# A change to a kernel

A Trainium2 kernel in raw Bass. Each change is traced through the code before it is run; then its result is given, and at the end why.

## The kernel

This version passes the check below. Parts that the changes do not touch are left out, as marked.

~~~python
import concourse.bass as bass
from concourse import mybir
from contextlib import ExitStack
F32 = mybir.dt.float32
F32R = mybir.dt.float32r
BF16 = mybir.dt.bfloat16
I32 = mybir.dt.int32
U32 = mybir.dt.uint32
ALU = mybir.AluOpType
ACT = mybir.ActivationFunctionType
AX = mybir.AxisListType
P = 128
BATCHES, SEQ, D = 128, 64, 128
HEADS, HD = 16, 8
EXPERTS, INNER, TOP_K = 8, 512, 2
TOKENS = BATCHES * SEQ
CAPACITY = -(-TOKENS * 5 // (EXPERTS * 4))
TILES = TOKENS // P
G = 4
CHUNKS = TILES // G
TOK = G * P
SLOTS = EXPERTS * CAPACITY
SLOT_TILES = CAPACITY // P
ROW_GATE, ROW_TOKEN, ROW = D, D + EXPERTS, D + EXPERTS + 8
PARTS = ROW // 16
NO_SLOT = 16384
LN_EPS, L2_EPS = 1e-5, 1e-12
RING = 6
ROWS_RING = 8
PLACES_RING = 4
IT = INNER // P
UNITS = [(0, 1), (1, 1)] + [(c, 2) for c in range(2, CHUNKS, 2)]
LAST = len(UNITS) - 1
DUO = 2 * G
UNASKED = SLOT_TILES * EXPERTS // TOP_K * 9 // 8
POOL_SUMS = (2, 3)
PAIR = 2
GROUPS = SLOT_TILES // PAIR
ALL_GROUPS = EXPERTS * GROUPS
PG = PAIR * P
STEPS = range(-1, CHUNKS + 3)
def valid(chunk):
    return 0 <= chunk < CHUNKS
def after(engine, sem, number):
    if number >= 0:
        engine.wait_ge(sem, number + 1)
def unit_of(chunk):
    return chunk if chunk < 2 else chunk // 2 + 1
def scatters(u):
    return UNITS[u][1] * G * TOP_K
def unasked(u):
    return min(max(UNASKED - UNITS[u][0] * G, 0) * TOP_K, scatters(u))
def may_be_full(u):
    return unasked(u) < scatters(u)
def first_half(s):
    return next((u for u, (first, number) in enumerate(UNITS) if first + number + 1 == s), None)
def second_half(s):
    return first_half(s - 1)
def tiles(u):
    first, number = UNITS[u]
    return slice(first % 2 * G, first % 2 * G + number * G)
class Local:
    def __init__(self, engine, sem):
        self.engine, self.sem, self.count, self.named = engine, sem, 0, {}
    def add(self, instruction, name=None):
        instruction.then_inc(self.sem, 1)
        self.count += 1
        self.named[name] = self.count
    def wait(self, name=None):
        self.engine.wait_ge(self.sem, self.named[name] if name else self.count)
def build(nc, x, ctx_t, wq_t, bq, wkv_t, bkv, wr_t, br, w_in, w_out, out, slots):
    with ExitStack() as stack:
        def sb(name, shape, dt=F32):
            return stack.enter_context(nc.sbuf_tensor(name, shape, dt))
        def sem(name):
            return stack.enter_context(nc.semaphore(name))
# ... lines 77 to 91 left out
        before = sb("before", [P, P], BF16)
# ... lines 93 to 142 left out
        wo_lo = sb("wo_lo", [P, 2, IT * D], F32R)
        xg = sb("xg", [P, 2, SLOT_TILES, ROW])
        gate = sb("gate", [P, 2, SLOT_TILES])
        filled = sb("filled", [P, EXPERTS, SLOT_TILES], U32)
        token = sb("token", [P, EXPERTS, SLOT_TILES], I32)
        xgt_hi = sb("xgt_hi", [P, 2, PG], F32R)
        xgt_lo = sb("xgt_lo", [P, 2, PG], F32R)
        hid_hi = sb("hid_hi", [P, 2, IT * PG], F32R)
        hid_lo = sb("hid_lo", [P, 2, IT * PG], F32R)
        yt = sb("yt", [P, 2, PG])
        y_sb = sb("y_sb", [P, 2, SLOT_TILES, D])
        ps0, ps1, ps2, ps3 = [stack.enter_context(nc.psum_tensor(f"ps{i}", [P, 1024], F32)) for i in range(4)]
        ps_kv = ps0[:, :].rearrange("p (g a d) -> p g a d", g=G, a=2)
        ps_state = ps1[:, :].rearrange("p (h g d) -> p h g d", h=2, g=G)
        ps_t, ps_q = ps2[:, 0:512], ps2[:, 512:1024]
        ps_o = ps3[:, 0:512].rearrange("p (g d) -> p g d", g=G)
        ps_logit = ps3[:, 512:512 + DUO * EXPERTS].rearrange("p (g e) -> p g e", g=DUO)
        ps_rank = ps3[:, 768:768 + DUO * EXPERTS].rearrange("p (g e) -> p g e", g=DUO)
        ps_last = ps3[:, 896:896 + EXPERTS]
        ps_count = ps3[:, 912:912 + EXPERTS]
        HALF = IT * PG // 2
        def output_at(i):
            return 0 if i == 1 else i - 2 if i > 2 else -1
        def turned(t):
            e, g = t // GROUPS, t % GROUPS
            u = e * (GROUPS + 1) + g + (g >= 2)
            return ps2[:, 512 * (u % 2):512 * (u % 2) + PG]
        def centred(e):
            return (ps0, ps1, ps2)[min(e, 2)][:, 0:INNER]
# ... lines 172 to 200 left out
        wi_centred, weights_high, weights_low = map(sem, ("wi_centred", "weights_high", "weights_low"))
        gates_made = sem("gates_made")
        rows_added = [sem(f"rows_added{b}") for b in range(2)]
        group_turned, xgt_high, xgt_low, up_done, hid_high, hid_low = map(
            sem, ("group_turned", "xgt_high", "xgt_low", "up_done", "hid_high", "hid_low"))
        yt_made, y_turned, down_done, y_made = map(sem, ("yt_made", "y_turned", "down_done", "y_made"))
        up_half, high_half, low_half = map(sem, ("up_half", "high_half", "low_half"))
        x_q = x.rearrange("(q p k g) d -> q p k g d", p=P, k=2, g=G)
        out_q = out[0:TOKENS, :].rearrange("(q p k g) r -> q p k g r", p=P, k=2, g=G)
        out_parts = out.rearrange("n (q w) -> (n q) w", q=PARTS)
        slots_e = slots.rearrange("(e p j) r -> e p j r", e=EXPERTS, p=P)
        def norms_of(s):
            return slice(0 if valid(s + 1) else 1, 2 if valid(s - 2) else 1)
        block = stack.enter_context(nc.Block())
        @block.sync
        def _(sp):
            def load(u):
                first, number = UNITS[u]
                last, b = first + number - 1, first % RING
                if last >= RING:
                    after(sp, x1_made, last - RING)
                    after(sp, kv_projected, last - RING)
                if u > 0:
                    sp.dma_start(x_sb[:, b:b + number], x_q[first // 2][:, first % 2:first % 2 + number]) \
                        .then_inc(x_loaded[u], 16)
                sp.dma_start(ct_sb[:, b:b + number, :], ctx_t[:, first * TOK:(first + number) * TOK]
                             .rearrange("d (k t) -> d k t", k=number)).then_inc(ct_loaded[u], 16)
            def store(u):
                if u is None:
                    return
                first, number = UNITS[u]
                b = first % ROWS_RING
                after(sp, place_ready, u)
                sp.dma_start(out_q[first // 2][:, first % 2:first % 2 + number], rows[:, b:b + number]) \
                    .then_inc(x1_stored[u], 16)
            def load_weights(e):
                par = e % 2
                sp.dma_start(wi_sb[:, par, :], w_in[e]).then_inc(weights_loaded[par], 16)
                sp.dma_start(wo_sb[:, par, :].rearrange("p (t h) -> p t h", t=IT),
                             w_out[e].rearrange("p (t h) -> p t h", t=IT)).then_inc(weights_loaded[par], 16)
            def load_slots(e):
                par = e % 2
                sp.dma_start(xg[:, par, 0:PAIR, :], slots_e[e][:, 0:PAIR, :]).then_inc(xg_begun[par], 16)
                sp.dma_start(xg[:, par, PAIR:SLOT_TILES, :], slots_e[e][:, PAIR:SLOT_TILES, :]) \
                    .then_inc(xg_loaded[par], 16)
            sp.dma_start(bkv_sb[:, :], bkv.rearrange("(a d) -> a d", a=1).broadcast_to([P, 2 * D])) \
# ... lines 247 to 266 left out
            for e in range(2, EXPERTS):
                sp.wait_ge(weights_low, 2 * (e - 2) + 2)
                load_weights(e)
                after(sp, group_turned, (e - 2) * GROUPS + GROUPS - 1)
                after(sp, gates_made, e - 2)
                sp.wait_ge(rows_added[e % 2], 16 * SLOT_TILES * (e // 2))
                load_slots(e)
        @block.gpsimd
        def _(pool):
# ... lines 276 to 290 left out
            def sum_squares(s):
                squares = sq[:, :, :, :].rearrange("p g a (h i) -> p (g a h) i", i=HD)
                sums_of = ss[:, :, :, :].rearrange("p g a h -> p (g a h)")
                after(pool, kv_squared, s)
                order.add(pool.tensor_tensor(fours[:, :, :], squares[:, :, 0:4], squares[:, :, 4:8], ALU.add))
                order.wait()
                order.add(pool.tensor_tensor(twos[:, :, :], fours[:, :, 0:2], fours[:, :, 2:4], ALU.add))
                order.wait()
                after(pool, kv_rooted, s - 1)
                order.add(pool.tensor_tensor(sums_of, twos[:, :, 0], twos[:, :, 1], ALU.add))
                order.wait()
                pool.tensor_scalar(sums_of, sums_of, L2_EPS * L2_EPS, None, ALU.max).then_inc(norms_ready, 1)
# ... lines 303 to 310 left out
            order.add(pool.affine_select(out=ident[:, :], in_=ident[:, :], compare_op=ALU.not_equal, fill=1.0,
                                         base=0, pattern=[[-1, P]], channel_multiplier=1))
            pool.affine_select(out=centre[:, :], in_=centre[:, :], compare_op=ALU.not_equal, fill=1.0 - 1.0 / D,
                               base=0, pattern=[[-1, P]], channel_multiplier=1)
            order.add(pool.affine_select(out=head_mask[:, :], in_=head_mask[:, :], compare_op=ALU.is_ge, fill=0.0,
                                         base=0, pattern=[[-HD, HEADS], [0, HD]], channel_multiplier=1))
            order.wait()
            pool.affine_select(out=head_mask[:, :], in_=head_mask[:, :], compare_op=ALU.is_ge, fill=0.0,
                               base=HD - 1, pattern=[[HD, HEADS], [0, HD]], channel_multiplier=-1)
            pool.affine_select(out=before[:, :], in_=before[:, :], compare_op=ALU.is_gt, fill=0.0,
                               base=0, pattern=[[1, P]], channel_multiplier=-1)
            pool.drain().then_inc(consts_made, 2)
            pool.iota(iota8[:, :], pattern=[[1, EXPERTS]], base=0, channel_multiplier=0,
                      allow_small_or_imprecise_dtypes=True)
            pool.iota(slot_no[:, :], pattern=[[1, SLOT_TILES]], base=0, channel_multiplier=SLOT_TILES,
                      allow_small_or_imprecise_dtypes=True)
            pool.iota(token_no[:, :], pattern=[[DUO * P * PARTS, TILES // DUO], [PARTS, DUO]], base=0,
                      channel_multiplier=DUO * PARTS)
            pool.iota(token[:, :, :], pattern=[[0, EXPERTS], [0, SLOT_TILES]], base=TOKENS * PARTS,
                      channel_multiplier=PARTS)
            pool.memset(zeros[:, :], 0.0)
            pool.memset(rows[:, :, :, ROW_TOKEN + 1:ROW], 0.0)
            pool.drain().then_inc(pads_cleared, 1)
            split_biases()
            for s in POOL_SUMS:
                sum_squares(s)
            def keep_pace(u, pair):
                c = sum(UNITS[u]) + 1
                if pair == 1 and valid(c):
                    after(pool, x1_made, c)
                if pair == 2 and valid(c + 2):
                    after(pool, q_projected, c + 2)
                if pair == 3 and valid(c + 3):
                    after(pool, kv_projected, c + 3)
                if pair == 4 and valid(c + 1):
                    after(pool, attended, c + 1)
                if pair == 5 and valid(c + 2):
                    after(pool, state_summed, c + 2)
                if pair == 6:
                    if valid(c + 3):
                        after(pool, q_projected, c + 3)
                    elif valid(c + 1):
                        after(pool, x1_made, c + 1)
                if pair == 7:
                    if valid(c + 4):
                        after(pool, kv_projected, c + 4)
                    elif valid(c + 2):
                        after(pool, x1_made, c + 2)
            def scatter(u, begin, end):
                first, number = UNITS[u]
                for j in range(begin, end):
                    c = first + j // (G * TOP_K)
                    if j % 2 == 0:
                        keep_pace(u, j // 2)
                    pool.indirect_dma_start(
                        slots[:, :], bass.IndirectOffsetOnAxis(ap=place_no[:, u % PLACES_RING, j:j + 1], axis=0),
                        rows[:, c % ROWS_RING, j // TOP_K % G, :], None, bounds_check=SLOTS - 1, oob_is_err=False,
                    ).then_inc(rows_sent[u], 16)
            for u in range(LAST + 1):
                if u < LAST:
                    after(pool, place_ready, u)
                    scatter(u, 0, unasked(u))
                if u < LAST and may_be_full(u):
                    least = pool.value_load(fewest[0:1, u:u + 1])
                    with pool.If(least < CAPACITY):
                        scatter(u, unasked(u), scatters(u))
                        pool.wait_ge(rows_sent[u], 16 * scatters(u))
                if u == LAST:
                    for w in range(LAST):
                        if unasked(w):
                            pool.wait_ge(rows_sent[w], 16 * unasked(w))
                    pool.wait_ge(last_counted, 1)
                    least = pool.value_load(fewest[0:1, u:u + 1])
                    with pool.If(least < CAPACITY):
                        after(pool, place_ready, u)
                        scatter(u, 0, scatters(u))
                        pool.wait_ge(rows_sent[u], 16 * scatters(u))
                        pool.sem_inc(slots_ready, 1)
                    with pool.Else():
                        pool.sem_inc(slots_ready, 1)
            for u in range(LAST + 1):
                pool.wait_ge(x1_stored[u], 16)
            pool.wait_ge(dummies_stored, 16)
            for e in range(EXPERTS):
                after(pool, gates_made, e)
                if e > 0:
                    pool.wait_ge(rows_added[(e - 1) % 2], 16 * SLOT_TILES * ((e - 1) // 2 + 1))
                for j in range(SLOT_TILES):
                    if j % PAIR == 0:
                        after(pool, y_made, e * GROUPS + j // PAIR)
                    pool.indirect_dma_start(
                        out_parts, bass.IndirectOffsetOnAxis(ap=token[:, e, j:j + 1], axis=0),
                        y_sb[:, e % 2, j, :], None, compute_op=ALU.add,
                    ).then_inc(rows_added[e % 2], 16)
            pool.drain()
            for b in range(2):
                pool.wait_ge(rows_added[b], 16 * SLOT_TILES * (EXPERTS // 2))
        @block.scalar
        def _(act):
            act.dma_start(x_sb[:, 0], x_q[0][:, 0]).then_inc(x_loaded[0], 16)
            act.dma_start(wq_sb[:, :], wq_t).then_inc(small_loaded, 16)
            act.dma_start(bq_sb[:, :], bq.rearrange("(p a) -> p a", a=1)).then_inc(small_loaded, 16)
            act.dma_start(wr_sb[:, :], wr_t).then_inc(small_loaded, 16)
            act.wait_ge(consts_made, 2)
            act.activation(unused[:, :], eps_sb[:, :], ACT.Sqrt)
            def roots(s):
                if valid(s + 1) or valid(s - 2):
                    after(act, var_ready, s + 1)
                    after(act, scales_ready, s)
                    act.activation(std[:, norms_of(s), :], mean_var[:, s % 2, norms_of(s), :, 1], ACT.Sqrt,
                                   bias=eps_sb[:, :]).then_inc(std_ready, 1)
            def norm1(n):
                after(act, scales_ready, n)
                after(act, x_turned, n - 2)
                for g in range(G):
                    ins = act.activation(xn[:, n % 2, g, :], x_sb[:, n % RING, g, :], ACT.Identity,
                                         scale=inv[:, (n - 1) % ROWS_RING, 0, g:g + 1], bias=shift[:, (n - 1) % 2, g:g + 1])
                ins.then_inc(x_normed, 1)
            def high_part(e, which):
                par = e % 2
                if which == 0:
                    after(act, wi_centred, e)
                    act.copy(wi_hi[:, par, :], centred(e)).then_inc(weights_high, 1)
                else:
                    act.wait_ge(weights_loaded[par], 32 * (e // 2 + 1))
                    act.copy(wo_hi[:, par, :], wo_sb[:, par, :]).then_inc(weights_high, 1)
            for s in STEPS:
                n, l = s + 1, s - 2
                u = second_half(s)
                if s == 0:
                    act.wait_ge(small_loaded, 16 * 4)
                if s == 0:
                    after(act, x_turned, s)
                    act.copy(xnt[:, :], ps_t).then_inc(xnt_made, 1)
                if valid(s):
                    after(act, kv_projected, s)
                    after(act, norms_ready, s - 1)
                    act.activation(sq[:, :, :, :], ps_kv, ACT.Square).then_inc(kv_squared, 1)
                if valid(s) and s > 0:
                    after(act, x_turned, s)
                    after(act, q_projected, s - 1)
                    act.copy(xnt[:, :], ps_t).then_inc(xnt_made, 1)
                if valid(s):
                    after(act, state_summed, s - 2)
                    act.copy(kvb[:, s % 2], ps_kv).then_inc(kv_copied, 1)
                    if u is None:
                        roots(s)
                if u is not None:
                    after(act, shift_ready, u)
                    act.activation(expo[:, tiles(u), :], shifted[:, tiles(u), :], ACT.Exp).then_inc(exp_ready, 1)
                    if s < CHUNKS + 2:
                        act.activation(unused[:, :], eps_sb[:, :], ACT.Sqrt)
                    if valid(s):
                        roots(s)
                if valid(l):
                    after(act, x1_turned, l)
                    after(act, logits_ready, l - 1)
                    act.copy(x1t[:, :], ps_t).then_inc(x1t_made, 1)
                if not valid(s):
                    roots(s)
                if valid(s):
                    after(act, norms_ready, s)
                    act.activation(kv_norm[:, :, :, :], ss[:, :, :, :], ACT.Sqrt).then_inc(kv_rooted, 1)
                    if s == 0:
                        norm1(n)
                    after(act, q_projected, s)
                    after(act, attended, s - 2)
                    act.activation(qt[:, s % 2, :], ps_q, ACT.Identity, bias=bq_sb[:, :]).then_inc(qt_made, 1)
                if valid(n) and s != 0:
                    norm1(n)
                if s in (CHUNKS, CHUNKS + 2):
                    for which in range(2):
                        high_part((s - CHUNKS) // 2, which)
            after(act, group_turned, 0)
            act.copy(xgt_hi[:, 0, :], turned(0)).then_inc(xgt_high, 1)
            act.wait_ge(up_half, 1)
            act.activation(hid_hi[:, 0, 0:HALF], ps0[:, 0:HALF], ACT.Relu).then_inc(high_half, 1)
            after(act, up_done, 0)
            act.activation(hid_hi[:, 0, HALF:], ps0[:, HALF:], ACT.Relu).then_inc(hid_high, 1)
            after(act, group_turned, 1)
            act.copy(xgt_hi[:, 1, :], turned(1)).then_inc(xgt_high, 1)
            for i in range(1, ALL_GROUPS + 2):
                t, y = i + 1, output_at(i)
                if 0 <= y:
                    after(act, down_done, y)
                    after(act, y_turned, y - 2)
                    act.copy(yt[:, y % 2, :], ps3[:, 512 * (y % 2):512 * (y % 2) + PG]).then_inc(yt_made, 1)
                if t < ALL_GROUPS:
                    after(act, group_turned, t)
                    after(act, up_done, t - 2)
                    act.copy(xgt_hi[:, t % 2, :], turned(t)).then_inc(xgt_high, 1)
                if 0 <= y:
                    e = y // GROUPS
                    if y % GROUPS == 0:
                        after(act, gates_made, e)
                        if e >= 2:
                            act.wait_ge(rows_added[e % 2], 16 * SLOT_TILES * (e // 2))
                    after(act, y_turned, y)
                    for q in range(PAIR):
                        j = y % GROUPS * PAIR + q
                        ins = act.activation(y_sb[:, e % 2, j, :],
                                             ps3[:, 512 * (y % 2) + PG + P * q:512 * (y % 2) + PG + P * (q + 1)],
                                             ACT.Copy, scale=gate[:, e % 2, j:j + 1])
                    ins.then_inc(y_made, 1)
                if i < ALL_GROUPS:
                    after(act, up_done, i)
                    after(act, down_done, i - 2)
                    act.activation(hid_hi[:, i % 2, :], [ps0, ps1][i % 2][:, :], ACT.Relu).then_inc(hid_high, 1)
                if i < ALL_GROUPS and i % GROUPS < 2 and 1 < i // GROUPS + 1 < EXPERTS:
                    high_part(i // GROUPS + 1, i % GROUPS)
        @block.vector
        def _(dve):
            order = Local(dve, dve_order)
            order.add(dve.memset(earlier[:, 0, :], 0.0))
            def spread(scalars, t):
                return scalars.broadcast_to([P, t.stop - t.start, EXPERTS])
            def stats(n):
                dve.wait_ge(x_loaded[unit_of(n)], 16)
                for g in range(G):
                    ins = dve.bn_stats(sums[:, (n - 1) % 2, 0, g, :], x_sb[:, n % RING, g, :])
                order.add(ins, "sums 1")
            def means(s):
                order.wait("sums 1" if valid(s + 1) else "sums 2")
                for ln in range(2)[norms_of(s)]:
                    for g in range(G):
                        ins = dve.bn_aggr(mean_var[:, s % 2, ln, g, :], sums[:, s % 2, ln, g, :])
                ins.then_inc(var_ready, 1)
            def invert(s):
                after(dve, std_ready, s + 1)
                order.add(dve.reciprocal(inv[:, s % ROWS_RING, norms_of(s), :], std[:, norms_of(s), :]), "inverse")
            def shift_means(s):
                order.wait("inverse")
                if valid(s + 1):
                    dve.scalar_tensor_tensor(shift[:, s % 2, :], mean_var[:, s % 2, 0, :, 0], -1.0,
                                             inv[:, s % ROWS_RING, 0, :], ALU.mult, ALU.mult).then_inc(scales_ready, 1)
                else:
                    dve.sem_inc(scales_ready, 1)
            def sum_squares(s):
                after(dve, kv_squared, s)
                order.add(dve.tensor_reduce(ss[:, :, :, :], sq[:, :, :, :].rearrange("p g a (h i) -> p g a h i", i=HD),
                                            AX.X, ALU.add), "squares")
            def guard_norms(s):
                order.wait("squares")
                dve.tensor_scalar(ss[:, :, :, :], ss[:, :, :, :], L2_EPS * L2_EPS, None, ALU.max).then_inc(norms_ready, 1)
            def mask_state(a):
                after(dve, state_summed, a)
                after(dve, attended, a - 1)
                dve.tensor_tensor(state[:, :, :, :].rearrange("p h g d -> p (h g) d"),
                                  ps_state.rearrange("p h g d -> p (h g) d"),
                                  head_mask[:, None, :].broadcast_to([P, 2 * G, D]),
                                  ALU.mult).then_inc(state_made, 1)
            def norm_products(s):
                after(dve, kv_rooted, s)
                order.add(dve.tensor_tensor(key_scale[:, :, :], kv_norm[:, :, 0, :], kv_norm[:, :, 1, :], ALU.mult), "norms")
            def invert_norms(s):
                order.wait("norms")
                order.add(dve.reciprocal(key_scale[:, :, :], key_scale[:, :, :]), "key scale")
            def scale_keys(s):
                after(dve, kv_copied, s)
                order.wait("key scale")
                keys = kvb[:, s % 2, :, 0, :].rearrange("p g (h i) -> p g h i", i=HD)
                dve.tensor_tensor(keys, keys, key_scale[:, :, :, None].broadcast_to([P, G, HEADS, HD]),
                                  ALU.mult).then_inc(kn_made, 1)
            def residual(a):
                after(dve, attended, a)
                if a >= ROWS_RING:
                    w = unit_of(a - ROWS_RING)
                    dve.wait_ge(x1_stored[w], 16)
                    dve.wait_ge(rows_sent[w], 16 * scatters(w))
                dve.tensor_tensor(rows[:, a % ROWS_RING, :, 0:D], x_sb[:, a % RING], ps_o, ALU.add).then_inc(x1_made, 1)
            def stats2(a):
                after(dve, x1_made, a)
                for g in range(G):
                    ins = dve.bn_stats(sums[:, a % 2, 1, g, :], rows[:, a % ROWS_RING, g, 0:D])
                order.add(ins, "sums 2")
            def inverse2(u):
                first, number = UNITS[u]
                k = (first + 2) % ROWS_RING
                return inv[:, k:k + number, 1, :]
            def by_chunk(tile):
                return tile.rearrange("p (k g) e -> p k g e", g=G)
            def scale_logits(u, part):
                first, number = UNITS[u]
                if u == LAST:
                    first, number = first + part - 1, 1
                t = slice(first % 2 * G, first % 2 * G + number * G)
                k = (first + 2) % ROWS_RING
                after(dve, logits_ready, first + number - 1)
                order.add(dve.tensor_tensor(by_chunk(scaled[:, t, :]), by_chunk(ps_logit[:, t, :]),
                                            inv[:, k:k + number, 1, :, None].broadcast_to([P, number, G, EXPERTS]),
                                            ALU.mult), "scaled")
            def experts_of(t, signal):
                order.wait("scaled")
# ... lines 604 to 615 left out
            def choices_of(t):
                number = t.stop - t.start
                order.wait("best numbers")
                order.add(dve.tensor_tensor(
                    chosen[:, t, :, :], best_no[:, t, 0:TOP_K, None].broadcast_to([P, number, TOP_K, EXPERTS]),
                    iota8[:, None, None, :].broadcast_to([P, number, TOP_K, EXPERTS]), ALU.is_equal), "chosen")
                order.add(dve.tensor_scalar(first_slot[:, t, :], best_no[:, t, 0:TOP_K], float(CAPACITY), float(NO_SLOT),
                                            ALU.mult, ALU.add), "first slots")
                order.wait("chosen")
                order.add(dve.tensor_tensor(either[:, t, :], chosen[:, t, 0, :], chosen[:, t, 1, :], ALU.add), "either")
            def step(s):
                n, a, l = s + 1, s - 1, s - 2
                p1, p2 = first_half(s), second_half(s)
                if p1 is not None:
                    early, late = (slice(0, G), slice(G, DUO)) if p1 == LAST else (None, tiles(p1))
                if p2 is not None:
                    first, number = UNITS[p2]
# ... lines 633 to 635 left out
                if p2 is not None:
                    after(dve, exp_ready, p2)
                    order.wait("either")
                    dve.scalar_tensor_tensor(routed[:, t, :], expo[:, t, :], 0.0, either[:, t, :], ALU.is_gt,
                                             ALU.mult).then_inc(routed_ready, 1)
                    order.add(dve.tensor_reduce(total[:, t], expo[:, t, :], AX.X, ALU.add), "total")
                if valid(n) or valid(l):
# ... lines 643 to 663 left out
                if p2 is not None:
                    after(dve, rank_ready, p2)
                    order.add(dve.scalar_tensor_tensor(fits[:, t, :], ps_rank[:, t, :], float(CAPACITY), routed[:, t, :],
                                                       ALU.is_lt, ALU.mult), "fits")
                    if may_be_full(p2) and p2 < LAST:
                        dve.tensor_reduce(fewest[0:1, p2:p2 + 1], ps_rank[0:1, t.start + unasked(p2) // TOP_K, :],
# ... lines 670 to 673 left out
                    dve.scalar_tensor_tensor(place[:, t, :], ps_rank[:, t, :], -float(NO_SLOT), fits[:, t, :], ALU.add,
                                             ALU.mult).then_inc(rank_taken, 1)
                if valid(n) or valid(l):
                    shift_means(s)
                if s == CHUNKS + 1:
                    choices_of(early)
                if p2 is not None:
                    order.wait("inverse total")
                    order.add(dve.tensor_tensor(coef[:, 0:number, :], total[:, t].rearrange("p (k g) -> p k g", g=G),
                                                inverse2(p2), ALU.mult), "coef")
                if valid(a):
                    mask_state(a)
                if p2 is not None:
                    after(dve, rank_taken, p2)
                    order.add(dve.tensor_tensor(
                        place_k[:, t, :, :], chosen[:, t, :, :],
                        place[:, t, None, :].broadcast_to([P, number * G, TOP_K, EXPERTS]), ALU.mult), "places by choice")
                if valid(s):
                    norm_products(s)
                if p2 is not None:
                    order.wait("coef")
                    dve.tensor_tensor(rows[:, k:k + number, :, ROW_GATE:ROW_TOKEN], by_chunk(expo[:, t, :]),
                                      coef[:, 0:number, :, None].broadcast_to([P, number, G, EXPERTS]), ALU.mult)
                    order.wait("places by choice")
                    order.add(dve.tensor_reduce(place_f[:, t, :], place_k[:, t, :, :], AX.X, ALU.add), "slots")
                if valid(s):
                    invert_norms(s)
                if p2 is not None:
                    dve.tensor_copy(rows[:, k:k + number, :, ROW_TOKEN].rearrange("p k g -> p (k g)").bitcast(I32),
                                    token_no[:, first * G:(first + number) * G])
                    order.wait("slots")
                    if p2 >= PLACES_RING:
                        dve.wait_ge(rows_sent[p2 - PLACES_RING], 16 * scatters(p2 - PLACES_RING))
                    dve.tensor_tensor(place_no[:, p2 % PLACES_RING, 0:columns],
                                      place_f[:, t, :].rearrange("p g k -> p (g k)"),
                                      first_slot[:, t, :].rearrange("p g k -> p (g k)"), ALU.add).then_inc(place_ready, 1)
                if valid(s):
                    scale_keys(s)
                if s == CHUNKS:
                    dve.wait_ge(last_summed, 1)
                    scale_logits(LAST, 1)
                    dve.tensor_reduce(fewest[0:1, LAST:LAST + 1], ps_last[0:1, :], AX.X, ALU.min).then_inc(last_counted, 1)
                if p1 is not None:
                    scale_logits(p1, 2)
                if valid(a):
                    residual(a)
                if p1 is not None:
                    experts_of(late, shift_ready)
                if valid(a):
                    stats2(a)
                if p1 is not None:
                    choices_of(late)
            def low_part(e, which):
                par = e % 2
                after(dve, weights_high, 2 * e + which)
                if which == 0:
                    dve.tensor_tensor(wi_lo[:, par, :], centred(e), wi_hi[:, par, :].bitcast(F32),
                                      ALU.subtract).then_inc(weights_low, 1)
                else:
                    dve.tensor_tensor(wo_lo[:, par, :], wo_sb[:, par, :], wo_hi[:, par, :].bitcast(F32),
                                      ALU.subtract).then_inc(weights_low, 1)
            for s in STEPS:
                if s == 0:
                    dve.wait_ge(small_loaded, 16 * 4)
                if s == 2:
                    dve.wait_ge(pads_cleared, 1)
                    dve.wait_ge(wr_turned, 1)
                    dve.tensor_copy(wr_mid[:, :], ps_logit[:, 0, :]).then_inc(wr_ready, 1)
                step(s)
            def turned_low(t):
                after(dve, xgt_high, t)
                dve.tensor_tensor(xgt_lo[:, t % 2, :], turned(t),
                                  xgt_hi[:, t % 2, :].bitcast(F32), ALU.subtract).then_inc(xgt_low, 1)
            def gates_of(e):
                par = e % 2
                dve.wait_ge(xg_loaded[par], 16 * (e // 2 + 1))
                if e >= 2:
                    after(dve, y_made, (e - 2) * GROUPS + GROUPS - 1)
                dve.tensor_copy(gate[:, par, :], xg[:, par, :, ROW_GATE + e])
                if e == 0:
                    order.wait("filled")
                dve.copy_predicated(token[:, e, :], filled[:, e, :],
                                    xg[:, par, :, ROW_TOKEN].bitcast(I32)).then_inc(gates_made, 1)
            turned_low(0)
            low_part(0, 1)
            dve.wait_ge(high_half, 1)
            dve.scalar_tensor_tensor(hid_lo[:, 0, 0:HALF], ps0[:, 0:HALF], 0.0, hid_hi[:, 0, 0:HALF].bitcast(F32),
                                     ALU.max, ALU.subtract).then_inc(low_half, 1)
            after(dve, hid_high, 0)
            dve.scalar_tensor_tensor(hid_lo[:, 0, HALF:], ps0[:, HALF:], 0.0, hid_hi[:, 0, HALF:].bitcast(F32),
                                     ALU.max, ALU.subtract).then_inc(hid_low, 1)
            dve.wait_ge(all_summed, 1)
            order.add(dve.tensor_tensor(filled[:, :, :], slot_no[:, None, :].broadcast_to([P, EXPERTS, SLOT_TILES]),
                                        ps_count[:, :, None].broadcast_to([P, EXPERTS, SLOT_TILES]), ALU.is_lt), "filled")
            turned_low(1)
            low_part(1, 0)
            gates_of(0)
            low_part(1, 1)
            for i in range(1, ALL_GROUPS):
                t = i + 1
                if t < ALL_GROUPS:
                    turned_low(t)
                    if t % GROUPS == 1:
                        gates_of(t // GROUPS)
                after(dve, hid_high, i)
                after(dve, down_done, i - 2)
                dve.scalar_tensor_tensor(hid_lo[:, i % 2, :], [ps0, ps1][i % 2][:, :], 0.0,
                                         hid_hi[:, i % 2, :].bitcast(F32), ALU.max,
                                         ALU.subtract).then_inc(hid_low, 1)
                if i % GROUPS < 2 and 1 < i // GROUPS + 1 < EXPERTS:
                    low_part(i // GROUPS + 1, i % GROUPS)
        @block.tensor
        def _(pe):
            def idle_products(number):
                for _ in range(number):
                    pe.matmul(ps_q[:, 0:P], ones[:, :], ones[:, :], start=True, stop=True)
            pe.wait_ge(ones_made, 1)
            idle_products(52)
            pe.wait_ge(consts_made, 2)
            def centre_wi(e):
                pe.wait_ge(weights_loaded[e % 2], 32 * (e // 2 + 1))
                pe.matmul(centred(e), centre[:, :], wi_sb[:, e % 2, :], start=True, stop=True).then_inc(wi_centred, 1)
            def turn_input(n):
                after(pe, x_normed, n)
                for g in range(G):
                    ins = pe.transpose(ps_t[:, P * g:P * (g + 1)], xn[:, n % 2, g, :], ident[:, :])
                ins.then_inc(x_turned, 1)
            for s in STEPS:
                n, a, l = s + 1, s - 1, s - 2
                u = second_half(s)
                if valid(a):
                    after(pe, kn_made, a)
                    after(pe, state_made, a - 1)
                    for g in range(G):
                        for h in range(2):
                            half = slice(SEQ * h, SEQ * (h + 1))
                            ins = pe.matmul(ps_state[:, h, g, :], kvb[half, a % 2, g, 0, :], kvb[half, a % 2, g, 1, :],
                                            start=True, stop=True)
                    ins.then_inc(state_summed, 1)
                if valid(l):
                    after(pe, x1_made, l)
                    after(pe, xnt_made, min(s, CHUNKS - 1))
                    after(pe, x1t_made, l - 1)
                    for g in range(G):
                        ins = pe.transpose(ps_t[:, P * g:P * (g + 1)], rows[:, l % ROWS_RING, g, 0:D], ident[:, :])
                    ins.then_inc(x1_turned, 1)
                if s == CHUNKS:
                    after(pe, qt_made, CHUNKS - 1)
                    idle_products(35)
                if s == CHUNKS + 1:
                    idle_products(8)
                if s == 0:
                    pe.wait_ge(small_loaded, 16 * 4)
                    pe.matmul(ps_logit[:, 0, :], centre[:, :], wr_sb[:, :], start=True, stop=True).then_inc(wr_turned, 1)
                if valid(s):
                    after(pe, xnt_made, s)
                    after(pe, qt_made, s - 1)
                    pe.matmul(ps_q, wq_sb[:, :], xnt[:, :], start=True, stop=True).then_inc(q_projected, 1)
                if valid(n):
                    if s == -1:
                        pe.wait_ge(kv_consts_loaded, 16)
                    pe.wait_ge(ct_loaded[unit_of(n)], 16)
                    after(pe, kv_copied, s)
                    if n == 0:
                        for g in range(G):
                            pe.matmul(ps0[:, 256 * g:256 * (g + 1)], ct_sb[:, 0, P * g:P * (g + 1)], wkv_sb[:, :],
                                      start=g % 2 == 0, stop=False)
                        turn_input(0)
                        pe.wait_ge(bias_ready, 1)
                        for g in range(G):
                            ins = pe.matmul(ps0[:, 256 * g:256 * (g + 1)], ones[:, :], bkv_rows[:, :],
                                            start=False, stop=g % 2 == 1)
                    else:
                        for g in range(G):
                            bank = ps0[:, 256 * g:256 * (g + 1)]
                            pe.matmul(bank, ct_sb[:, n % RING, P * g:P * (g + 1)], wkv_sb[:, :], start=True, stop=False)
                            ins = pe.matmul(bank, ones[:, :], bkv_rows[:, :], start=False, stop=True)
                    ins.then_inc(kv_projected, 1)
                if u is not None:
                    after(pe, routed_ready, u)
                    t = tiles(u)
                    pe.matmul(ps_rank[:, t, :], before[:, :], routed[:, t, :], start=True, stop=False)
                    for g in range(1, t.stop - t.start):
                        pe.matmul(ps_rank[:, t.start + g:t.stop, :], ones[:, :], routed[:, t.start:t.stop - g, :],
                                  start=False, stop=False)
                    pe.matmul(ps_rank[:, t, :], ones[:, :],
                              earlier[:, u % 2, None, :].broadcast_to([P, t.stop - t.start, EXPERTS]),
                              start=False, stop=True).then_inc(rank_ready, 1)
                if s == CHUNKS:
                    after(pe, kv_copied, CHUNKS - 1)
# ... lines 864 to 895 left out
                if valid(n) and n > 0:
                    if valid(l):
                        after(pe, x1t_made, l)
                    else:
                        after(pe, xnt_made, s)
                    turn_input(n)
            idle_products(5)
            def turn_back(y):
                after(pe, yt_made, y)
                after(pe, y_made, y - 2)
                for q in range(PAIR):
                    ins = pe.transpose(ps3[:, 512 * (y % 2) + PG + P * q:512 * (y % 2) + PG + P * (q + 1)],
                                       yt[:, y % 2, P * q:P * (q + 1)], ident[:, :])
                ins.then_inc(y_turned, 1)
            def turn(t):
                e, g = t // GROUPS, t % GROUPS
                if g < 2:
                    pe.wait_ge((xg_begun, xg_loaded)[g][e % 2], 16 * (e // 2 + 1))
                if g == 3 and e + 1 < EXPERTS:
                    after(pe, weights_low, 2 * (e + 1))
                else:
                    after(pe, xgt_low, t - 1 if g == 2 else t - 2)
                for q in range(PAIR):
                    ins = pe.transpose(turned(t)[:, P * q:P * (q + 1)],
                                       xg[:, e % 2, g * PAIR + q, 0:D], ident[:, :])
                ins.then_inc(group_turned, 1)
            def up(i, k):
                par = i // GROUPS % 2
                bank = [ps0, ps1][i % 2][:, PG * k:PG * (k + 1)]
                w_hi, w_lo = (w[:, par, P * k:P * (k + 1)] for w in (wi_hi, wi_lo))
                pe.matmul(bank, w_hi, xgt_hi[:, i % 2, :], start=True, stop=False)
                pe.matmul(bank, w_hi, xgt_lo[:, i % 2, :], start=False, stop=False)
                return pe.matmul(bank, w_lo, xgt_hi[:, i % 2, :], start=False, stop=True)
            def down(m, k):
                par = m // GROUPS % 2
                bank = ps3[:, 512 * (m % 2):512 * (m % 2) + PG]
                h_hi, h_lo = (h[:, m % 2, PG * k:PG * (k + 1)] for h in (hid_hi, hid_lo))
                w_hi, w_lo = (w[:, par, D * k:D * (k + 1)] for w in (wo_hi, wo_lo))
                pe.matmul(bank, w_hi, h_hi, start=(k == 0), stop=False)
                pe.matmul(bank, w_hi, h_lo, start=False, stop=False)
                return pe.matmul(bank, w_lo, h_hi, start=False, stop=(k == IT - 1))
# ... lines 937 to 956 left out
            ins.then_inc(down_done, 1)
            for i in range(1, ALL_GROUPS + 2):
                t, m, y = i + 1, i - 1, output_at(i)
                if t < ALL_GROUPS:
                    turn(t)
                if i < ALL_GROUPS:
                    e = i // GROUPS
                    if i % GROUPS == 0:
                        after(pe, weights_low, 2 * e)
                    if i == 1:
# ... lines 967 to 973 left out
                    ins.then_inc(up_done, 1)
                    if i % GROUPS == 0 and 1 < e + 1 < EXPERTS:
                        centre_wi(e + 1)
                elif 0 <= y:
                    turn_back(y)
                if 0 < m < ALL_GROUPS:
                    if m % GROUPS == 0:
                        after(pe, weights_low, 2 * (m // GROUPS) + 1)
                    after(pe, hid_low, m)
                    after(pe, y_made, m - 2)
                    for k in range(IT):
                        ins = down(m, k)
                    ins.then_inc(down_done, 1)
def kernel(x, ctx_1024, L0_xattn_Wq, L0_xattn_bq, L0_xattn_Wk, L0_xattn_bk, L0_xattn_Wv, L0_xattn_bv,
# ... lines 988 to 992 left out
    arrays = {
# ... lines 994 to 996 left out
        "bq": np.asarray(L0_xattn_bq),
        "wkv_t": np.concatenate([np.asarray(L0_xattn_Wk).T, np.asarray(L0_xattn_Wv).T], axis=1),
        "bkv": np.concatenate([np.asarray(L0_xattn_bk), np.asarray(L0_xattn_bv)]),
        "wr_t": np.asarray(L0_ffn_W_router).T,
# ... lines 1001 to 1005 left out
    drams = [nc.dram_tensor(name + "_dram", a.shape, F32, kind="ExternalInput").ap() for name, a in arrays.items()]
    out = nc.dram_tensor("out_dram", (TOKENS + P, ROW), F32, kind="ExternalOutput").ap()
    slots = nc.dram_tensor("slots_dram", (SLOTS, ROW), F32).ap()
# ... lines 1009 to 1013 left out
~~~

## The check

Each version is built for the chip and then run in the instruction-level simulator with its race detector on. The run must end, and the outputs must be finite and agree with the reference within bounds. A version can fail by a data race, a semaphore race, a deadlock, NaN or inf, wrong values, a read of memory that it has not written, or a refusal by the build. The simulator fills memory that was never written with NaN and refuses most reads of bytes that still belong to an earlier tile.

## Change 1, to the kernel above

~~~diff
--- before.py
+++ after.py
@@ -398,10 +398,16 @@
                 for j in range(SLOT_TILES):
                     if j % PAIR == 0:
                         after(pool, y_made, e * GROUPS + j // PAIR)
-                    pool.indirect_dma_start(
-                        out_parts, bass.IndirectOffsetOnAxis(ap=token[:, e, j:j + 1], axis=0),
-                        y_sb[:, e % 2, j, :], None, compute_op=ALU.add,
-                    ).then_inc(rows_added[e % 2], 16)
+                    if e == 0:
+                        pool.indirect_dma_start(
+                            out_parts, bass.IndirectOffsetOnAxis(ap=token[:, e, j:j + 1], axis=0),
+                            y_sb[:, e % 2, j, :], None,
+                        ).then_inc(rows_added[e % 2], 16)
+                    else:
+                        pool.indirect_dma_start(
+                            out_parts, bass.IndirectOffsetOnAxis(ap=token[:, e, j:j + 1], axis=0),
+                            y_sb[:, e % 2, j, :], None, compute_op=ALU.add,
+                        ).then_inc(rows_added[e % 2], 16)
             pool.drain()
             for b in range(2):
                 pool.wait_ge(rows_added[b], 16 * SLOT_TILES * (EXPERTS // 2))
@@ -499,7 +505,7 @@
                     after(act, group_turned, t)
                     after(act, up_done, t - 2)
                     act.copy(xgt_hi[:, t % 2, :], turned(t)).then_inc(xgt_high, 1)
-                if 0 <= y:
+                if GROUPS <= y:
                     e = y // GROUPS
                     if y % GROUPS == 0:
                         after(act, gates_made, e)
@@ -769,8 +775,20 @@
             low_part(1, 0)
             gates_of(0)
             low_part(1, 1)
-            for i in range(1, ALL_GROUPS):
-                t = i + 1
+            def first_outputs(y):
+                after(dve, y_turned, y)
+                for q in range(PAIR):
+                    j = y * PAIR + q
+                    ins = dve.scalar_tensor_tensor(y_sb[:, 0, j, :],
+                                                   ps3[:, 512 * (y % 2) + PG + P * q:512 * (y % 2) + PG + P * (q + 1)],
+                                                   gate[:, 0, j:j + 1], xg[:, 0, j, 0:D], ALU.mult, ALU.add)
+                ins.then_inc(y_made, 1)
+            for i in range(1, ALL_GROUPS + 2):
+                t, y = i + 1, output_at(i)
+                if 0 <= y < GROUPS:
+                    first_outputs(y)
+                if i >= ALL_GROUPS:
+                    continue
                 if t < ALL_GROUPS:
                     turned_low(t)
                     if t % GROUPS == 1:
~~~

### Trace

1. The hunks, in the diff's order.
 - Pool: for `e == 0` the ten indirect DMAs into `out_parts` become plain writes. `rows_added[0]` still gets 16 each.
 - ACT: `if 0 <= y` becomes `if GROUPS <= y`. With SLOT_TILES = 1280/128 = 10, PAIR = 2 and GROUPS = 5, outputs y = 0..4 leave ACT, with their waits on `gates_made` 0 and `y_turned`.
 - DVE: `first_outputs(y)` reads `ps3`, `gate[:, 0, j]` and `xg[:, 0, j, 0:D]`, writes `y_sb[:, 0, j]` and increments `y_made`. It waits only on `y_turned`.
 - DVE: the loop now runs to `ALL_GROUPS + 2`, with `continue` from 40 on.

2. Are the values still right? A row of `slots` is a copy of `rows`, whose first 128 columns are x1, and `xg` is loaded from it. `first_outputs` makes y*gate + x1, and the plain write replaces the stored x1 in `out`. Pool waits for every `x1_stored` before e = 0, and for `rows_added[0]` >= 160 before e = 1, so later experts add onto finished rows. The two experts of a token differ. Values hold for filled slots.

3. Can plain writes of e = 0 meet each other? Within an expert the ten DMAs have no wait between them. The initial `token` gives an unfilled slot the row TOKENS + p for every j, so two unfilled slots of one partition would name one row. An expert receives 8192*2/8 = 2048 choices on average against a capacity of 1280, and UNASKED = 45 tiles is built around that. With all 1280 slots filled, `copy_predicated` replaces every dummy index. The router inputs are not printed, so this stays a small remainder.

4. Are the new operands legal? `scalar_tensor_tensor` takes one PSUM tensor (`ps3`), one SBUF tensor, and an SBUF `[P, 1]` fp32 scalar, and writes fp32 to SBUF. The Trainium skill's PSUM page allows one PSUM tensor input for VectorE. All start at partition 0.

5. Does the DVE loop deadlock? The first outputs fall at i = 1, 3, 4, 5, 6 for y = 0, 1, 2, 3, 4.
 - i = 1: `y_turned` >= 1 needs PE `turn_back(0)`. PE's `turn(2)` needs `xgt_low` >= 2, given by `turned_low(1)` before the loop. `yt_made` 0 needs `down_done` 0, which needs `hid_low` 0, also earlier.
 - i = 3: `down(1)` needs `hid_low` >= 2 (DVE i = 1). `up(3)` uses `turned_low(3)` (DVE i = 2), and `turn(4)` needs `xgt_low` >= 3.
 - i = 5: `down(3)` needs `y_made` >= 2 (DVE i = 3). `turn(6)` needs `xgt_low` >= 5 (DVE i = 3).
 - i = 6: `turn(7)` needs `xgt_low` >= 7 (DVE i = 5). `down(4)` needs `y_made` >= 3 (DVE i = 4).
 - i = 40, 41: y = 38, 39 call nothing, then `continue`.
 No cycle appears in the printed lines. Part of PE's `up` loop is left out (967 to 973).

6. Is the `ps3` bank safe with a new reader? Bank y % 2 is written by `down(y + 2)` only after `after(pe, y_made, m - 2)`. `turn_back(y)` follows `yt_made`, so ACT has finished its read of that bank before DVE starts. ACT's `yt` read for y + 2 follows `down_done` y + 2. These three edges keep PE and ACT out of the bank.

7. Can two engines' increments of `y_made` mix? DVE makes 1..5 and ACT the sixth at y = 5. ACT's `y_turned` >= 6 comes from PE's `turn_back(5)` at i = 7, which waits only for `y_made` >= 4. PE's `up(7)` reads `xgt_lo` of group 7, written by `turned_low(7)` at DVE i = 6, after `first_outputs(4)`. If `turn_back(5)` follows that wait, the fifth increment precedes the sixth. Its place is in the omitted lines, so this stays open. A semaphore fed by two engines is not new by itself: `norms_ready` is one.

8. Are `xg[:, 0]` and `y_sb[:, 0]` released correctly? `load_slots(2)` waits for `rows_added[0]` >= 160. Pool issues the last of those only after `y_made` >= 5, so DVE's reads of `xg` are over. The first write of `y_sb[:, 0]` has no earlier reader. `gates_of(2)` waits for `y_made` >= 5 before rewriting `gate[:, 0]`.

9. Who writes `gate[:, 0, j]`, and what orders that write before the new read? `dve.tensor_copy(gate[:, par, :], xg[:, par, :, ROW_GATE + e])` in `gates_of(0)` writes it, with no increment. Next come `copy_predicated` (increments `gates_made`), then `low_part(1, 1)` (`weights_low` = 4), then `first_outputs(0)` at i = 1. Before the change the reader was ACT, behind `after(act, gates_made, e)`. That wait was removed for e = 0, and DVE has no `after(dve, gates_made, 0)`.

10. Could `y_turned` >= 1 bring the order indirectly? It needs a DVE increment from `gates_made` 1 or later in its chain.
 - `turn_back(0)` waits for `yt_made` >= 1. ACT's copy waits for `down_done` >= 1.
 - `down(0)` depends on `hid_low` 0 and on `wo_lo` from `low_part(0, 1)`, both before `gates_of(0)`.
 - `turn(2)` waits for `xgt_low` >= 2, from `turned_low(1)`, before `gates_of(0)`.
 - `up(1)` into `ps1` needs at most `low_part(1, 0)` (`weights_low` >= 3), again before it.
 - `weights_low` >= 4 is first asked by `down(5)`, and `gates_made` by ACT at y = 5.
 No printed edge leads from the gate copy to `first_outputs(0)`.

11. Does program order on DVE suffice? The Trainium skill's VectorE page says that the DRAIN does not make a same-engine read-after-write safe, names a `[P, 1]` scalar operand as the stale case, and says that an intervening DVE op removed the effect on silicon. Two ops intervene here, so silicon may be right, but the check has a race detector. This kernel orders even distant DVE pairs: `order.wait("filled")` stands although `turned_low(1)` and `low_part(1, 0)` lie between writer and reader, and `stats2` waits on DVE's own `x1_made`. The new read has no counterpart. For y = 1 at i = 3 the chain passes through `hid_low` 1, incremented after the gate copy, so only y = 0 is exposed.

12. Weighing. The unordered write and read of `gate[:, 0, 0:2]` on DVE is present on every schedule and is met at the first new instruction. The `y_made` handover at y = 5 and dummy rows are only possible faults and come later. Values, banks and progress otherwise hold. The forecast is a data race on `gate`, with doubt over omitted PE lines and over how the detector treats same-engine pairs with ops between them.

Verdict before the run: it fails with a data race (chance of passing: 35 in 100).

### Result

The version failed with a data race.

~~~text
RaceCondition: Single-core race (core 0)
READ(gate) without proper synchronization with prior op WRITE(gate) which is DVE instruction #718, but this READ is only synchronized with DVE instructions through #717.
Prior Instruction I-3087 : DVE TensorCopy wait:S[xg_loaded0]>=16 out=[dt.float32@gate_set:[[20, 128], [1, 10]]] in=[dt.float32@xg_set+128:[[2880, 128], [144, 10]]] 
Current Instruction I-3093 : DVE TensorScalarPtr wait:S[y_turned]>=1 out=[dt.float32@y_sb_set:[[2560, 128], [1, 128]]] in=[dt.float32@ps3_set+256:[[1024, 128], [1, 128]], dt.float32@gate_set:[[20, 128], [1, 1]], dt.float32@xg_set:[[2880, 128], [1, 128]]] op0=AluOpType.mult reverse0=False op1=AluOpType.add reverse1=False apply_transpose=False is_tensor_scalar_addr=False is_scalar_tensor_tensor=True is_tensor_tensor_scan=False negate_second_output=False 
~~~

## Trying a fix

Step 9 found this: DVE TensorCopy I-3087 (#718) in `gates_of(0)` writes `gate`; I-3093, the first `first_outputs(0)` instruction, is synchronized only through #717. Waiting for `gates_made` >= 1 restores, once for all five outputs, the order that ACT had.

~~~diff
--- before.py
+++ after.py
@@ -776,4 +776,5 @@
             gates_of(0)
             low_part(1, 1)
+            after(dve, gates_made, 0)
             def first_outputs(y):
                 after(dve, y_turned, y)
~~~

The wait covers `copy_predicated`, which follows the gate copy on DVE, as ACT's wait did. Its increment is already issued, so no cycle arises; later `gates_made` increments follow the wait. What remains is the `y_made` handover from DVE to ACT at y = 5, likely ordered by left-out PE lines, and e = 0 plain writes, which may be judged to overlap at dummy rows. Passing is more likely than not. Chance of passing: 72 in 100.

The patched version passed the check.

The run confirms that one wait on `gates_made` is enough for the check; the patched version was not run on a chip. The patch cures the fault and keeps the whole change; DVE only holds its first output until `copy_predicated` is done. An increment on the gate copy itself, kept with `order.add` and waited for, would also do. That left-out PE lines order the `y_made` handover stays a guess.

## Why change 1 failed

The deciding rule is the message's: a same-engine read needs synchronization with the write. Before the change, ACT read the gate behind `after(act, gates_made, e)`, and the move to DVE left that wait behind. The Trainium skill's VectorE page measured that one intervening DVE op removes the stale scalar. Two intervene here, so a chip would probably read correct gates and only the checker objects (not run on a chip).

The trace in hindsight. Steps 9 to 11 decided it, and the message's "through #717" matches step 10's `low_part(1, 0)` bound. One clause of step 10 is false: `gates_made` first asked "by ACT at y = 5". Pool's `after(pool, gates_made, e)` at e = 0 and SP's `after(sp, gates_made, e - 2)` at e = 2 ask for >= 1 earlier; neither feeds `y_turned` for y = 0, so the finding stands. The doubts over the `y_made` handover in step 7 and the dummy rows in step 3 stand unchanged in the patched version, and the check raised neither on these inputs; the chip is not settled. Step 3's "no wait between them" is inexact too: `after(pool, y_made, ...)` stands before each pair of the ten DMAs, and what is absent is a wait on `rows_added`. Steps 5, 7 and 10 rested partly on left-out PE lines.

To carry over. When a consumer moves to the engine that produces its operand, trace whether the waits that remain reach the producer's compute instruction, or a later compute instruction on that engine, and carry over the wait its old engine held where they stop before it.
